# A change to a kernel

A Trainium2 kernel in raw Bass. Each change is traced through the code before it is run; then its result is given, and at the end why.

## The inputs

From the reference program:

~~~python
kernel_name = 'mk_audio_tower_d1_tok_audfeat256_r4_fec024'
~~~

The reference program's inputs, by name, type and shape:

~~~text
x: float32 [64, 125, 16]
L0_tok_W: float32 [64, 256]
L0_tok_b: float32 [64]
L0_tok_gamma: float32 [64]
L0_tok_beta: float32 [64]
L0_attn_Wq: float32 [64, 512]
L0_attn_Wk: float32 [64, 512]
L0_attn_Wv: float32 [64, 512]
L0_attn_Wo: float32 [512, 64]
L0_ffn_gate_w: float32 [64, 16]
L0_ffn_gate_b: float32 [16]
L0_ffn_w1: float32 [16, 64, 128]
L0_ffn_b1: float32 [16, 128]
L0_ffn_w2: float32 [16, 128, 64]
L0_ffn_b2: float32 [16, 64]
L0_ffn_gamma: float32 [64]
L0_ffn_beta: float32 [64]
~~~

## The kernel

This version passes the check below. Parts that the changes do not touch are left out, as marked.

~~~python
from contextlib import ExitStack
import concourse.bass as bass
from concourse import mybir
B, S, FEAT = 64, 125, 16
PATCH, STRIDE = 16, 8
P = (S - PATCH) // STRIDE + 1
D, H, E, F = 64, 8, 16, 128
C = STRIDE * FEAT
Q = P + PATCH // STRIDE - 1
TOK = B * P
T = 112
NT = TOK // T
BT = T // P
HALVES = 2
TH = NT // HALVES
N = TH * T
QUADS = 4
W = T // QUADS
PAD = 32
HP = H // 2
EP = E // 2
EPS = 1e-5
APART = -2.0 ** 100
ROWS = 6 * D + 2 * E + E + EP
def audio_tower(nc, x_in, first_in, rows_in, attn_in, w1_in, w2_in, gate_in, sel_in, out):
    F32, F32R = mybir.dt.float32, mybir.dt.float32r
    ALU, ACT, AX = mybir.AluOpType, mybir.ActivationFunctionType, mybir.AxisListType
    ctx = ExitStack()
    with ctx:
        def sb(name, shape, dt=F32):
            return ctx.enter_context(nc.sbuf_tensor(name, shape, dt))
        def sem(name):
            return ctx.enter_context(nc.semaphore(name))
        def f32(ap):
            return ap.bitcast(F32)
        first = sb("first", [128, 2 * D + 128])
        tokwT = first[:, 0:2 * D].rearrange("p (c d) -> p c d", d=D)
        ident = first[:, 2 * D:2 * D + 128]
        rows = sb("rows", [128, ROWS])
        tokb, tokg, tokbe, ffng, ffnbe = (rows[0:T, i * D:(i + 1) * D] for i in range(5))
        gateb, ids = rows[0:T, 5 * D:5 * D + E], rows[0:T, 5 * D + E:5 * D + 2 * E]
        idup, b12T = rows[:, 5 * D + 2 * E:6 * D + 2 * E], rows[:, 6 * D + 2 * E:]
        attn_w = sb("attn_w", [128, HP * (128 + D + 128 + D)])
        wqT = attn_w[:, 0:HP * 128].rearrange("p (a n) -> p a n", n=128)
        wkT = attn_w[:, HP * 128:HP * 192].rearrange("p (a n) -> p a n", n=D)
        wvT = attn_w[:, HP * 192:HP * 320].rearrange("p (a n) -> p a n", n=128)
        wo_sb = attn_w[:, HP * 320:HP * 384].rearrange("p (a n) -> p a n", n=D)
        gw_raw = sb("gw_raw", [128, E])
        w1_raw = sb("w1_raw", [128, E, F])
        w2_sb = sb("w2_sb", [128, E, D])
        sel_raw = sb("sel_raw", [2 * E, EP * 128 + 128 + N])
        sel = sb("sel", [2 * E, EP * 128], F32R)
        apart_j, apart_i = sb("apart_j", [2, 128], F32R), sb("apart_i", [2, N], F32R)
        fold = sb("fold", [128, 2, D], F32R)
        a_hi, a_lo = sb("a_hi", [128, HP, 2, D], F32R), sb("a_lo", [128, HP, 2, D], F32R)
        b_hi, b_lo = sb("b_hi", [128, HP, 2, D], F32R), sb("b_lo", [128, HP, 2, D], F32R)
        gw_hi, gw_lo = sb("gw_hi", [128, E], F32R), sb("gw_lo", [128, E], F32R)
        w1_hi, w1_lo = sb("w1_hi", [128, E, F], F32R), sb("w1_lo", [128, E, F], F32R)
        xT = sb("xT", [128, HALVES, 2, N])
# ... lines 60 to 64 left out
        xn = sb("xn", [T, NT, D])
        dev = sb("dev", [T, NT, D])
        xn2 = sb("xn2", [T, NT, D])
# ... lines 68 to 70 left out
        stack = sb("stack", [T, NT, 2, D], F32R)
        stack2 = sb("stack2", [T, NT, 2, D], F32R)
# ... lines 73 to 98 left out
        acc = xT_flat[:, 2 * N:4 * N].rearrange("p (i n) -> p i n", n=N)
        bank = [ctx.enter_context(nc.psum_tensor(f"bank{i}", [128, 512], F32)) for i in range(8)]
        ld_x = [sem(f"ld_x{i}") for i in range(HALVES)]
        ld_first, ld_rows, ld_attn, ld_gw, ld_w1, ld_w2, ld_sel = (
            sem(n) for n in ("ld_first", "ld_rows", "ld_attn", "ld_gw", "ld_w1", "ld_w2", "ld_sel"))
        stored = sem("stored")
        (pe_y, pe_a, pe_b, pe_xs, pe_xff, pe_t, pe_u, pe_s, pe_av, pe_oT, pe_xs2, pe_lg, pe_gT, pe_z, pe_g, pe_o,
         pe_fin) = (sem(n) for n in (
# ... lines 107 to 118 left out
        pool_pads, pool_bd, pool_half, pool_rstd, pool_w1, pool_acc, pool_h1b = (
            sem(n) for n in ("pool_pads", "pool_bd", "pool_half", "pool_rstd", "pool_w1", "pool_acc", "pool_h1b"))
        block = ctx.enter_context(nc.Block())
        def tiles(h):
            return range(h * TH, (h + 1) * TH)
        def half(ap, h):
            return ap[:, h * TH:(h + 1) * TH, :]
        STEPS = [(h, p) for h in range(HALVES) for p in range(EP)]
        @block.sync
        def _(sp):
            for h in range(HALVES):
                sp.dma_start(xT[:, h, :, :], x_in[h]).then_inc(ld_x[h], 16)
            sp.dma_start(attn_w[:, :], attn_in).then_inc(ld_attn, 16)
            sp.dma_start(w1_raw[:, :, :], w1_in).then_inc(ld_w1, 16)
            sp.dma_start(w2_sb[:, :, :], w2_in).then_inc(ld_w2, 16)
            ov = out.rearrange("b p d -> (b p) d").rearrange("(t p) d -> p t d", p=T)
            for h in range(HALVES):
                sp.wait_ge(dve_out, h + 1)
                sp.dma_start(ov[:, h * TH:(h + 1) * TH, :], half(res, h)).then_inc(stored, 16)
            sp.wait_ge(stored, 16 * HALVES)
        @block.gpsimd
        def _(pool):
            nc.gpsimd.memset(mhalf[:, :], -0.5).then_inc(pool_half, 1)
            nc.gpsimd.memset(f32(xs[:, :, :]), 0.0).then_inc(pool_pads, 1)
            nc.gpsimd.memset(bd[:, 0, :, :, :, :], 0.0).then_inc(pool_bd, 1)
            def inverse_root(n, h, count):
                pool.wait_ge(dve_var, count)
                nc.gpsimd.tensor_tensor(rstd[:, n, h * TH:(h + 1) * TH], var[:, n, h * TH:(h + 1) * TH],
                                        mhalf[:, h * TH:(h + 1) * TH], ALU.pow).then_inc(pool_rstd, 1)
            pool.wait_ge(pool_half, 1)
            for n in range(2):
                for h in range(HALVES):
                    inverse_root(n, h, 2 * n + h + 1)
            pool.wait_ge(act_w1, 1)
            for c in range(8):
                r = slice(c * E // 8, (c + 1) * E // 8)
                nc.gpsimd.tensor_tensor(w1_lo[:, r, :], w1_raw[:, r, :], f32(w1_hi[:, r, :]),
                                        ALU.subtract).then_inc(pool_w1, 1)
            for h in range(HALVES):
                inverse_root(2, h, 4 + h + 1)
            for h in range(HALVES):
                pool.wait_ge(dve_h1, h + 1)
                nc.gpsimd.tensor_tensor(half(h1b, h), half(h1, h), ffnbe.unsqueeze(1).broadcast_to([T, TH, D]),
                                        ALU.add).then_inc(pool_h1b, 1)
            for k, (h, p) in enumerate(STEPS):
                if 0 < p < EP - 1:
                    pool.wait_ge(dve_part, k + 1)
                    if p > 1:
                        pool.wait_ge(pool_acc, h * (EP - 2) + p - 1)
                    nc.gpsimd.tensor_tensor(acc[:, h, :], acc[:, h, :], part[:, k % 2, :],
                                            ALU.add).then_inc(pool_acc, 1)
                if h == 1 and p == 2:
                    inverse_root(3, 0, 7)
            inverse_root(3, 1, 8)
        @block.scalar
        def _(act):
            act.dma_start(first[:, :], first_in).then_inc(ld_first, 16)
            act.dma_start(rows[:, :], rows_in).then_inc(ld_rows, 16)
            act.dma_start(gw_raw[:, :], gate_in).then_inc(ld_gw, 16)
            act.dma_start(sel_raw[:, :], sel_in).then_inc(ld_sel, 16)
            act.wait_ge(dve_idle, 1)
            nc.scalar.activation(warm[:, :], idle[:, 0:1], ACT.Sigmoid)
            act.wait_ge(ld_sel, 16)
            nc.scalar.copy(apart_j[:, :], sel_raw[0:2, EP * 128:EP * 128 + 128])
            nc.scalar.copy(apart_i[:, :], sel_raw[0:2, EP * 128 + 128:])
            nc.scalar.copy(sel[:, :], sel_raw[:, 0:EP * 128]).then_inc(act_sel, 1)
            act.wait_ge(ld_gw, 16)
            nc.scalar.copy(gw_hi[:, :], gw_raw[:, :]).then_inc(act_gw, 1)
            for par, bk in enumerate((7, 0)):
                act.wait_ge(pe_a, par + 1)
                nc.scalar.copy(a_hi[:, :, par, :], bank[bk][:, 0:HP * D].rearrange("p (a d) -> p a d", d=D)
                               ).then_inc(act_a, 1)
            for par, bk in enumerate((1, 6)):
                act.wait_ge(pe_b, par + 1)
                nc.scalar.copy(b_hi[:, :, par, :], bank[bk][:, 0:HP * D].rearrange("p (a d) -> p a d", d=D)
                               ).then_inc(act_b, 1)
            def high_part(dst, src, ready, signal, h):
                act.wait_ge(ready, h + 1)
                nc.scalar.copy(dst[:, h * TH:(h + 1) * TH, 0, :], half(src, h)).then_inc(signal, 1)
            high_part(stack, xn, dve_xn, act_hi, 0)
            act.wait_ge(ld_w1, 16)
            nc.scalar.copy(w1_hi[:, :, :], w1_raw[:, :, :]).then_inc(act_w1, 1)
            high_part(stack, xn, dve_xn, act_hi, 1)
            T_BANK = ((0, 1, 6, 7), (6, 7, 3, 5))
            U_BANK = ((2, 3, 4, 5), (2, 4, 6, 7))
            S_BANK = ((0, 1), (1, 3))
            def move_xs(h):
                act.wait_ge(pool_pads, 1)
                act.wait_ge(pe_xs, h + 1)
                nc.scalar.copy(xs[:, h * TH * QUADS:(h + 1) * TH * QUADS, 0:W],
                               bank[2][:, 0:N].rearrange("p (q w) -> p q w", w=W)).then_inc(act_xs, 1)
            def move_t(h):
                for p in (0, 2):
                    act.wait_ge(pe_t, HP * h + p + 1)
                    nc.scalar.copy(tT[:, p, h * N:(h + 1) * N], bank[T_BANK[h][p]][:, 0:N]).then_inc(act_t, 1)
            def move_u(h):
                for i in (0, 2):
                    act.wait_ge(pe_u, TH * h + i + 1)
                    nc.scalar.copy(u[:, h * TH + i, :], bank[U_BANK[h][i]][:, :]).then_inc(act_u, 1)
            def sigmoids(h):
                for par in range(2):
                    act.wait_ge(pe_s, 2 * h + par + 1)
                    nc.scalar.activation(att[:, h, :, par * 2 * HP:(par + 1) * 2 * HP, :],
                                         bank[S_BANK[h][par]][:, 0:N].rearrange("p (c a w) -> p c a w", a=2 * HP, w=W),
                                         ACT.Sigmoid, scale=float(D) ** 0.5).then_inc(act_sig, 1)
            def expand(h):
                act.wait_ge(act_sig, 2 * h + 2)
                if h == 0:
                    act.wait_ge(pool_bd, 1)
                else:
                    act.wait_ge(dve_zero, 1)
                for tp in range(TH // 2):
                    for q in (0, 1):
                        r = slice(q * PAD, (q + 1) * PAD)
                        nc.scalar.copy(bd[r, h, tp, :, q, :], att[r, h, tp, :, :]).then_inc(act_bd, 1)
            def move_av(h):
                act.wait_ge(pe_av, h + 1)
                nc.scalar.activation(oT[:, h, :], bank[h][:, 0:TH // 2 * T], ACT.Relu).then_inc(act_oT, 1)
            def move_xs2(h):
                act.wait_ge(pe_xs2, h + 1)
                nc.scalar.copy(xs2[:, h * N:(h + 1) * N], bank[(0, 7)[h]][:, 0:N]).then_inc(act_xs2, 1)
            def gate_weights(h):
                act.wait_ge(dve_gap, h + 1)
                nc.scalar.activation(gap[:, h, 1, :], gap[:, h, 0, :], ACT.Sigmoid, scale=-1.0)
                nc.scalar.activation(gap[:, h, 2, :], gap[:, h, 0, :], ACT.Sigmoid).then_inc(act_top, 1)
            move_xs(0)
            move_t(0)
            move_u(0)
            move_xs(1)
            sigmoids(0)
            expand(0)
            move_t(1)
            move_u(1)
            move_av(0)
            sigmoids(1)
            expand(1)
            def move_gT(h):
                act.wait_ge(pe_gT, h + 1)
                nc.scalar.copy(gT[:, h * N:(h + 1) * N], bank[(6, 7)[h]][0:2 * E, 0:N]).then_inc(act_gT, 1)
            def hidden(k):
                h, p = STEPS[k]
                act.wait_ge(pe_z, 2 * k + 1)
                if k >= 2:
                    act.wait_ge(pe_o, k - 1)
                nc.scalar.activation(h1e[:, k % 2, 0, :], bank[2 * (k % 2)][:, 0:N], ACT.Relu,
                                     bias=b12T[:, 2 * p:2 * p + 1]).then_inc(act_z, 1)
            def move_gates(k):
                act.wait_ge(pe_g, k + 1)
                if k >= 2:
                    act.wait_ge(dve_part, k - 1)
                nc.scalar.copy(gbc[:, k % 2, :], bank[6][:, 0:N]).then_inc(act_g, 1)
            high_part(stack2, xn2, dve_xn2, act_hi2, 0)
            move_av(1)
            move_xs2(0)
            hidden(0)
            gate_weights(0)
            high_part(stack2, xn2, dve_xn2, act_hi2, 1)
            hidden(1)
            move_gT(0)
            move_gates(0)
            move_xs2(1)
            for k in range(2, len(STEPS)):
                hidden(k)
                move_gates(k - 1)
                if k == 4:
                    gate_weights(1)
                if k == 6:
                    move_gT(1)
            move_gates(len(STEPS) - 1)
        @block.vector
        def _(dve):
            made = [0]
            def link(ins):
                made[0] += 1
                ins.then_inc(dve_link, 1)
                dve.wait_ge(dve_link, made[0])
            def bcast(row):
                return row.unsqueeze(1).broadcast_to([T, TH, row.shape[-1]])
            def wide(col, n):
                return col.unsqueeze(2).broadcast_to([T, TH, n])
            def statistics(n, src, h, gamma=None):
# ... lines 300 to 305 left out
                nc.vector.tensor_scalar(var[:, n, h * TH:(h + 1) * TH], mv[:, n, h * TH:(h + 1) * TH, 1], EPS, None,
                                        ALU.add).then_inc(dve_var, 1)
                last = nc.vector.tensor_tensor(half(dev, h), half(src, h),
                                               wide(mv[:, n, h * TH:(h + 1) * TH, 0], D), ALU.subtract)
                if gamma is not None:
                    link(last)
                    last = nc.vector.tensor_tensor(half(dev, h), half(dev, h), bcast(gamma), ALU.mult)
                link(last)
            def normalise(n, dst, h):
                dve.wait_ge(pool_rstd, 2 * n + h + 1)
                return nc.vector.tensor_tensor(half(dst, h), half(dev, h),
                                               wide(rstd[:, n, h * TH:(h + 1) * TH], D), ALU.mult)
            nc.vector.memset(idle[:, :].bitcast(mybir.dt.uint32), 0).then_inc(dve_idle, 1)
            nc.vector.memset(bd[:, 1, :, :, :, :], 0.0).then_inc(dve_zero, 1)
            dve.wait_ge(ld_rows, 16)
            nc.vector.tensor_copy(fold[:, :, :], idup.unsqueeze(1).broadcast_to([128, 2, D])).then_inc(dve_fold, 1)
            def embed(h):
                dve.wait_ge(pe_y, h + 1)
                nc.vector.tensor_tensor(half(yb, h), bank[2 + h][0:T, 0:TH * D].rearrange("p (t d) -> p t d", d=D),
                                        bcast(tokb), ALU.add).then_inc(dve_y, 1)
                dve.wait_ge(dve_y, h + 1)
                statistics(0, yb, h, gamma=tokg)
            def embed_norm(h):
                link(normalise(0, h0, h))
                link(nc.vector.tensor_tensor(half(h0, h), half(h0, h), bcast(tokbe), ALU.add))
                statistics(1, h0, h)
            embed(0)
            embed(1)
            embed_norm(0)
            embed_norm(1)
            for par, bk in enumerate((7, 0)):
                dve.wait_ge(act_a, par + 1)
                nc.vector.tensor_tensor(a_lo[:, :, par, :], bank[bk][:, 0:HP * D].rearrange("p (a d) -> p a d", d=D),
                                        f32(a_hi[:, :, par, :]), ALU.subtract).then_inc(dve_a, 1)
            for h in range(HALVES):
                normalise(1, xn, h).then_inc(dve_xn, 1)
                if h == 0:
                    for par, bk in enumerate((1, 6)):
                        dve.wait_ge(act_b, par + 1)
                        nc.vector.tensor_tensor(b_lo[:, :, par, :],
                                                bank[bk][:, 0:HP * D].rearrange("p (a d) -> p a d", d=D),
                                                f32(b_hi[:, :, par, :]), ALU.subtract).then_inc(dve_b, 1)
                dve.wait_ge(act_hi, h + 1)
                dve.wait_ge(dve_xn, h + 1)
                nc.vector.tensor_tensor(stack[:, h * TH:(h + 1) * TH, 1, :], half(xn, h),
                                        f32(stack[:, h * TH:(h + 1) * TH, 0, :]), ALU.subtract).then_inc(dve_lo, 1)
            T_BANK = ((0, 1, 6, 7), (6, 7, 3, 5))
            U_BANK = ((2, 3, 4, 5), (2, 4, 6, 7))
            def move_xff(h):
                dve.wait_ge(pe_xff, h + 1)
                nc.vector.tensor_copy(xff[:, h * TH * QUADS:(h + 1) * TH * QUADS, :],
                                      bank[4][:, :]).then_inc(dve_xff, 1)
            def move_t(h):
                for p in (1, 3):
                    dve.wait_ge(pe_t, HP * h + p + 1)
                    nc.vector.tensor_copy(tT[:, p, h * N:(h + 1) * N], bank[T_BANK[h][p]][:, 0:N]).then_inc(dve_t, 1)
            def move_u(h):
                for i in (1, 3):
                    dve.wait_ge(pe_u, TH * h + i + 1)
                    nc.vector.tensor_copy(u[:, h * TH + i, :], bank[U_BANK[h][i]][:, :]).then_inc(dve_u, 1)
            def expand(h):
                dve.wait_ge(act_sig, 2 * h + 2)
                if h == 0:
                    dve.wait_ge(pool_bd, 1)
                for tp in range(TH // 2):
                    for q in (2, 3):
                        r = slice(q * PAD, (q + 1) * PAD)
                        nc.vector.tensor_copy(bd[r, h, tp, :, q, :], att[r, h, tp, :, :]).then_inc(dve_bd, 1)
            def residual(h):
                dve.wait_ge(pe_oT, h + 1)
                nc.vector.tensor_tensor(half(h1, h), bank[(5, 7)[h]][0:T, 0:TH * D].rearrange("p (t d) -> p t d", d=D),
                                        half(h0, h), ALU.add).then_inc(dve_h1, 1)
                dve.wait_ge(dve_h1, h + 1)
                statistics(2, h1, h)
            def second_norm(h):
                normalise(2, xn2, h).then_inc(dve_xn2, 1)
            def low_part(h):
                dve.wait_ge(act_hi2, h + 1)
                dve.wait_ge(dve_xn2, h + 1)
                nc.vector.tensor_tensor(stack2[:, h * TH:(h + 1) * TH, 1, :], half(xn2, h),
                                        f32(stack2[:, h * TH:(h + 1) * TH, 0, :]), ALU.subtract).then_inc(dve_lo2, 1)
            def gates(h):
                dve.wait_ge(pe_lg, h + 1)
                nc.vector.tensor_tensor(lg[:, h, :, :], bank[(6, 7)[h]][0:T, 0:TH * E].rearrange(
                    "p (t e) -> p t e", e=E), bcast(gateb), ALU.add).then_inc(dve_lg, 1)
                dve.wait_ge(dve_lg, h + 1)
                for i in range(TH):
                    last = nc.vector.max(top8[:, h, i, :], lg[:, h, i, :])
                link(last)
                nc.vector.tensor_tensor(gap[:, h, 0, :], top8[:, h, :, 1], top8[:, h, :, 0],
                                        ALU.subtract).then_inc(dve_gap, 1)
                for i in range(TH):
                    last = nc.vector.max_index(at8[:, h, i, :], top8[:, h, i, :], lg[:, h, i, :])
                link(last)
            def spread_gates(h):
                nc.vector.tensor_tensor(one1[:, h, :, :], bcast(ids), wide(at8[:, h, :, 0], E), ALU.is_equal)
                link(nc.vector.tensor_tensor(one2[:, h, :, :], bcast(ids), wide(at8[:, h, :, 1], E), ALU.is_equal))
                dve.wait_ge(act_top, h + 1)
                nc.vector.tensor_tensor(one1[:, h, :, :], one1[:, h, :, :], wide(gap[:, h, 1, :], E), ALU.mult)
                link(nc.vector.tensor_tensor(one2[:, h, :, :], one2[:, h, :, :], wide(gap[:, h, 2, :], E), ALU.mult))
                link(nc.vector.tensor_tensor(g[:, h, :, :], one1[:, h, :, :], one2[:, h, :, :], ALU.add))
                link(nc.vector.tensor_copy(gs[:, h, :, 0:E], g[:, h, :, :]))
                nc.vector.tensor_tensor(gs[:, h, :, E:2 * E], g[:, h, :, :], f32(gs[:, h, :, 0:E]),
                                        ALU.subtract).then_inc(dve_gate, 1)
# ... lines 410 to 424 left out
            def hidden(k):
                h, p = STEPS[k]
                dve.wait_ge(pe_z, 2 * k + 2)
                if k >= 2:
                    dve.wait_ge(pe_o, k - 1)
                nc.vector.tensor_scalar(h1e[:, k % 2, 1, :], bank[2 * (k % 2) + 1][:, 0:N],
                                        b12T[:, 2 * p + 1:2 * p + 2], 0.0, ALU.add, ALU.max).then_inc(dve_z, 1)
# ... lines 432 to 436 left out
            def finish(h):
                link(normalise(3, y2, h))
                dve.wait_ge(pool_h1b, h + 1)
                nc.vector.tensor_tensor(half(res, h), half(y2, h), half(h1b, h), ALU.add).then_inc(dve_out, 1)
            move_t(0)
            move_xff(0)
            move_u(0)
            expand(0)
            move_t(1)
            move_xff(1)
            move_u(1)
            dve.wait_ge(act_gw, 1)
            nc.vector.tensor_tensor(gw_lo[:, :], gw_raw[:, :], f32(gw_hi[:, :]), ALU.subtract).then_inc(dve_gw, 1)
            residual(0)
            expand(1)
            second_norm(0)
            low_part(0)
            residual(1)
            gates(0)
            hidden(0)
            second_norm(1)
            spread_gates(0)
            hidden(1)
            low_part(1)
            gated(0)
            for k in range(2, len(STEPS)):
                hidden(k)
                gated(k - 1)
                if k == 3:
                    gates(1)
                if k == 5:
                    spread_gates(1)
                if k == EP + 1:
                    finish_statistics(0)
# ... lines 471 to 476 left out
        def _(pe):
            mm = nc.tensor.matmul
            def keep_warm(n):
                for _ in range(n):
                    mm(bank[5][:, :], idle[:, 0:128], idle[:, :], start=True, stop=True)
            pe.wait_ge(dve_idle, 1)
            keep_warm(8)
            pe.wait_ge(ld_first, 16)
            for h in range(HALVES):
                pe.wait_ge(ld_x[h], 16)
                for i in range(TH):
                    for c in range(2):
                        last = mm(bank[2 + h][0:T, i * D:(i + 1) * D], xT[:, h, c, i * T:(i + 1) * T],
                                  tokwT[:, c, :], start=(c == 0), stop=(c == 1))
                last.then_inc(pe_y, 1)
            pe.wait_ge(ld_attn, 16)
            for par, bk in enumerate((7, 0)):
                r = slice(par * D, (par + 1) * D)
                for p in range(HP):
                    last = mm(bank[bk][:, p * D:(p + 1) * D], wqT[r, p, :], wkT[r, p, :], start=True, stop=True)
                last.then_inc(pe_a, 1)
            for par, bk in enumerate((1, 6)):
                r = slice(par * D, (par + 1) * D)
                for p in range(HP):
                    last = mm(bank[bk][:, p * D:(p + 1) * D], wvT[r, p, :], wo_sb[r, p, :], start=True, stop=True)
                last.then_inc(pe_b, 1)
            def features_first(h):
                pe.wait_ge(dve_lo, h + 1)
                for i, t in enumerate(tiles(h)):
                    last = nc.tensor.transpose(bank[2][:, i * T:(i + 1) * T], f32(stack[:, t, :, :]),
                                               ident[0:T, 0:T])
                last.then_inc(pe_xs, 1)
            def rejoin(h):
                mm(bank[4][:, :], fold[:, :, :], xs[:, h * TH * QUADS:(h + 1) * TH * QUADS, :],
                   start=True, stop=True).then_inc(pe_xff, 1)
            def queries(h, p, bk):
                rhs = xs[:, h * TH * QUADS:(h + 1) * TH * QUADS, 0:W]
                mm(bank[bk][:, 0:N], a_hi[:, p, :, :], rhs, start=True, stop=False)
                mm(bank[bk][:, 0:N], a_lo[:, p, :, :], rhs, start=False, stop=True).then_inc(pe_t, 1)
            def values(t, bk):
                lhs = xs[:, t * QUADS:(t + 1) * QUADS, :]
                mm(bank[bk][:, :], lhs, b_hi[:, :, :, :], start=True, stop=False)
                mm(bank[bk][:, :], lhs, b_lo[:, :, :, :], start=False, stop=True).then_inc(pe_u, 1)
# ... lines 520 to 543 left out
            def tokens_first(h, bk):
                pe.wait_ge(act_oT, h + 1)
                for tp in range(TH // 2):
                    last = nc.tensor.transpose(bank[bk][0:T, tp * 128:(tp + 1) * 128],
                                               oT[:, h, tp * T:(tp + 1) * T], ident)
                last.then_inc(pe_oT, 1)
            def features_first2(h, bk):
# ... lines 551 to 554 left out
                last.then_inc(pe_xs2, 1)
            def gate_logits(h, bk):
                pe.wait_ge(act_xs2, h + 1)
                for i, t in enumerate(tiles(h)):
                    for w, first in ((gw_hi, True), (gw_lo, False)):
                        last = mm(bank[bk][0:T, i * E:(i + 1) * E], xs2[:, t * T:(t + 1) * T], w[:, :],
                                  start=first, stop=not first)
                last.then_inc(pe_lg, 1)
            keep_warm(20)
            pe.wait_ge(dve_y, 2)
            features_first(0)
            pe.wait_ge(dve_a, 2)
            pe.wait_ge(dve_b, 2)
            pe.wait_ge(act_xs, 1)
            for p, bk in enumerate((0, 1, 6, 7)):
                queries(0, p, bk)
            pe.wait_ge(dve_fold, 1)
            rejoin(0)
            pe.wait_ge(dve_xff, 1)
            for i, bk in enumerate((2, 3, 4, 5)):
                values(i, bk)
            pe.wait_ge(act_u, 2)
            features_first(1)
            pe.wait_ge(act_t, 2)
            pe.wait_ge(dve_t, 2)
            pe.wait_ge(act_sel, 1)
            scores(0, (0, 1))
            pe.wait_ge(dve_u, 2)
            pe.wait_ge(act_xs, 2)
            for p, bk in enumerate((6, 7, 3, 5)):
                queries(1, p, bk)
# ... lines 586 to 591 left out
                values(TH + i, bk)
            pe.wait_ge(act_t, 4)
            pe.wait_ge(dve_t, 4)
            scores(1, (1, 3))
            tokens_first(0, 5)
            pe.wait_ge(act_u, 4)
            pe.wait_ge(dve_u, 4)
            attend(1)
            features_first2(0, 0)
            pe.wait_ge(dve_gw, 1)
            gate_logits(0, 6)
            def layer1(k):
                h, p = STEPS[k]
                if k >= 2:
                    pe.wait_ge(act_z, k - 1)
                    pe.wait_ge(dve_z, k - 1)
                for i in range(2):
                    z = bank[2 * (k % 2) + i][:, 0:N]
                    rhs = xs2[:, h * N:(h + 1) * N]
                    mm(z, w1_hi[:, 2 * p + i, :], rhs, start=True, stop=False)
                    mm(z, w1_lo[:, 2 * p + i, :], rhs, start=False, stop=True).then_inc(pe_z, 1)
            def spread(k):
                h, p = STEPS[k]
                pe.wait_ge(act_gT, h + 1)
                if k:
                    pe.wait_ge(act_g, k)
                mm(bank[6][:, 0:N], sel[:, p * 128:(p + 1) * 128], gT[:, h * N:(h + 1) * N],
                   start=True, stop=True).then_inc(pe_g, 1)
            def layer2(k):
                h, p = STEPS[k]
                pe.wait_ge(act_z, k + 1)
                pe.wait_ge(dve_z, k + 1)
                if k >= 2:
                    pe.wait_ge(dve_part, k - 1)
                for i in range(2):
                    last = mm(bank[4 + k % 2][i * D:(i + 1) * D, 0:N], w2_sb[:, 2 * p + i, :], h1e[:, k % 2, i, :],
                              start=True, stop=True)
                last.then_inc(pe_o, 1)
            def gates_first(h, bk):
                pe.wait_ge(dve_gate, h + 1)
                for i in range(TH):
                    last = nc.tensor.transpose(bank[bk][0:2 * E, i * T:(i + 1) * T], f32(gs[:, h, i, :]),
                                               ident[0:T, 0:T])
                last.then_inc(pe_gT, 1)
            def collect(h):
# ... lines 637 to 643 left out
                last.then_inc(pe_fin, 1)
            pe.wait_ge(pool_w1, 8)
            pe.wait_ge(act_oT, 2)
            layer1(0)
            tokens_first(1, 7)
            layer1(1)
            pe.wait_ge(ld_w2, 16)
            layer2(0)
            gates_first(0, 6)
            spread(0)
            pe.wait_ge(dve_h1, 2)
            features_first2(1, 7)
            for k in range(2, len(STEPS)):
                layer1(k)
                if k == 2:
                    gate_logits(1, 7)
                if k == EP - 2:
                    gates_first(1, 7)
                layer2(k - 1)
                spread(k - 1)
                if k == EP + 1:
                    pe.wait_ge(act_gT, 2)
                    collect(0)
            layer2(len(STEPS) - 1)
            spread(len(STEPS) - 1)
            pe.wait_ge(dve_var, 7)
            collect(1)
def kernel(**inputs):
    import numpy as _np
# ... lines 673 to 676 left out
    f4 = _np.float32
    def spread_rows(a, n=128):
        return _np.broadcast_to(a[None, :], (n, a.shape[0]))
    def by_pair(a):
        return a.reshape(-1, D, HP, 2).transpose(3, 1, 2, 0).reshape(128, HP, -1)
    rows = v["x"].reshape(B, S * FEAT)[:, :Q * C].reshape(B, Q, C)
    patches = _np.stack([rows[:, c:c + P] for c in range(2)])
    x_in = patches.reshape(2, HALVES, N, C).transpose(1, 3, 0, 2)
    first = _np.concatenate([v["tok_W"].reshape(D, 2, C).transpose(2, 1, 0).reshape(C, 2 * D),
                             _np.eye(128, dtype=f4)], axis=1)
    idup = _np.tile(_np.eye(D, dtype=f4), (2, 1))
    b2_pairs = v["ffn_b2"].reshape(EP, 2 * D).T
    rows_in = _np.concatenate(
        [spread_rows(v[n]) for n in ("tok_b", "tok_gamma", "tok_beta", "ffn_gamma", "ffn_beta", "ffn_gate_b")]
        + [spread_rows(_np.arange(E, dtype=f4)), idup, v["ffn_b1"].T, b2_pairs], axis=1)
    attn = [_np.tile(by_pair(v["attn_Wq"]), (1, 1, 2)), by_pair(v["attn_Wk"]),
            _np.tile(by_pair(v["attn_Wv"]), (1, 1, 2)),
            v["attn_Wo"].reshape(D, HP, 2, D).transpose(2, 0, 1, 3).reshape(128, HP, D)]
    attn_in = _np.concatenate([a.reshape(128, -1) for a in attn], axis=1)
    w1_in = _np.tile(v["ffn_w1"].transpose(1, 0, 2), (2, 1, 1))
    w2_in = v["ffn_w2"].transpose(1, 0, 2)
    gate_in = _np.tile(v["ffn_gate_w"], (2, 1))
    sel_in = _np.zeros((2 * E, EP * 128 + 128 + N), f4)
# ... lines 700 to 704 left out
    sel_in[0:2, EP * 128 + 128:] = _np.where(i // P == clip, 0.0, APART)
    nc = _bacc.Bacc("TRN2", target_bir_lowering=False, num_devices=1)
    arrays, args = {}, []
    for name, a in (("x", x_in), ("first", first), ("rows", rows_in), ("attn", attn_in), ("w1", w1_in),
                    ("w2", w2_in), ("gate", gate_in), ("sel", sel_in)):
        a = _np.ascontiguousarray(a)
        arrays[f"in_{name}_dram"] = a
        args.append(nc.dram_tensor(f"in_{name}_dram", a.shape, _mybir.dt.from_np(a.dtype), kind="ExternalInput").ap())
    out = nc.dram_tensor("out_dram", (B, P, D), _mybir.dt.float32, kind="ExternalOutput").ap()
# ... lines 714 to 717 left out
~~~

## The check

Each version is built for the chip and then run in the instruction-level simulator with its race detector on. The run must end, and the outputs must be finite and agree with the reference within bounds. A version can fail by a data race, a semaphore race, a deadlock, NaN or inf, wrong values, a read of memory that it has not written, or a refusal by the build. The simulator fills memory that was never written with NaN and refuses most reads of bytes that still belong to an earlier tile. The race detector takes semaphore waits and drains, with what follows from them, as order. Queue order serves between TensorE's matmuls and transposes, except in the row-tile case below; on another engine it does not order a compute instruction's write after an earlier compute instruction's read, whatever the distance. It also counts as data races, when nothing orders them, two engines on one PSUM bank and 32-partition quadrant, reads included; two matmuls from different row tiles of one tiling mode into one bank and quadrant; and two Pool instructions in which different Q7 cores both read or both write the same 16 partitions, the cores being counted from each operand's start partition. A wait on an engine's compute instruction covers its earlier compute instructions. Most reads of SBUF or PSUM bytes last written under another tensor's name are refused, padding included.

## Change 1, to the kernel above

~~~diff
--- before.py
+++ after.py
@@ -22,7 +22,7 @@
 EPS = 1e-5
 APART = -2.0 ** 100
 ROWS = 6 * D + 2 * E + E + EP
-def audio_tower(nc, x_in, first_in, rows_in, attn_in, w1_in, w2_in, gate_in, sel_in, out):
+def audio_tower(nc, x_in, first_in, rows_in, qk_in, vo_in, w1_in, w2_in, gate_in, sel_in, out):
     F32, F32R = mybir.dt.float32, mybir.dt.float32r
     ALU, ACT, AX = mybir.AluOpType, mybir.ActivationFunctionType, mybir.AxisListType
     ctx = ExitStack()
@@ -40,11 +40,8 @@
         tokb, tokg, tokbe, ffng, ffnbe = (rows[0:T, i * D:(i + 1) * D] for i in range(5))
         gateb, ids = rows[0:T, 5 * D:5 * D + E], rows[0:T, 5 * D + E:5 * D + 2 * E]
         idup, b12T = rows[:, 5 * D + 2 * E:6 * D + 2 * E], rows[:, 6 * D + 2 * E:]
-        attn_w = sb("attn_w", [128, HP * (128 + D + 128 + D)])
-        wqT = attn_w[:, 0:HP * 128].rearrange("p (a n) -> p a n", n=128)
-        wkT = attn_w[:, HP * 128:HP * 192].rearrange("p (a n) -> p a n", n=D)
-        wvT = attn_w[:, HP * 192:HP * 320].rearrange("p (a n) -> p a n", n=128)
-        wo_sb = attn_w[:, HP * 320:HP * 384].rearrange("p (a n) -> p a n", n=D)
+        qk_w = sb("qk_w", [128, 2, HP, 128])
+        vo_w = sb("vo_w", [128, 2, HP, 128])
         gw_raw = sb("gw_raw", [128, E])
         w1_raw = sb("w1_raw", [128, E, F])
         w2_sb = sb("w2_sb", [128, E, D])
@@ -99,8 +96,8 @@
         acc = xT_flat[:, 2 * N:4 * N].rearrange("p (i n) -> p i n", n=N)
         bank = [ctx.enter_context(nc.psum_tensor(f"bank{i}", [128, 512], F32)) for i in range(8)]
         ld_x = [sem(f"ld_x{i}") for i in range(HALVES)]
-        ld_first, ld_rows, ld_attn, ld_gw, ld_w1, ld_w2, ld_sel = (
-            sem(n) for n in ("ld_first", "ld_rows", "ld_attn", "ld_gw", "ld_w1", "ld_w2", "ld_sel"))
+        ld_first, ld_rows, ld_qk, ld_vo, ld_gw, ld_w1, ld_w2, ld_sel = (
+            sem(n) for n in ("ld_first", "ld_rows", "ld_qk", "ld_vo", "ld_gw", "ld_w1", "ld_w2", "ld_sel"))
         stored = sem("stored")
         (pe_y, pe_a, pe_b, pe_xs, pe_xff, pe_t, pe_u, pe_s, pe_av, pe_oT, pe_xs2, pe_lg, pe_gT, pe_z, pe_g, pe_o,
          pe_fin) = (sem(n) for n in (
@@ -126,9 +123,10 @@
         STEPS = [(h, p) for h in range(HALVES) for p in range(EP)]
         @block.sync
         def _(sp):
-            for h in range(HALVES):
-                sp.dma_start(xT[:, h, :, :], x_in[h]).then_inc(ld_x[h], 16)
-            sp.dma_start(attn_w[:, :], attn_in).then_inc(ld_attn, 16)
+            sp.dma_start(xT[:, 0, :, :], x_in[0]).then_inc(ld_x[0], 16)
+            sp.dma_start(qk_w[:, :, :, :], qk_in).then_inc(ld_qk, 16)
+            sp.dma_start(xT[:, 1, :, :], x_in[1]).then_inc(ld_x[1], 16)
+            sp.dma_start(vo_w[:, :, :, :], vo_in).then_inc(ld_vo, 16)
             sp.dma_start(w1_raw[:, :, :], w1_in).then_inc(ld_w1, 16)
             sp.dma_start(w2_sb[:, :, :], w2_in).then_inc(ld_w2, 16)
             ov = out.rearrange("b p d -> (b p) d").rearrange("(t p) d -> p t d", p=T)
@@ -146,16 +144,22 @@
                 nc.gpsimd.tensor_tensor(rstd[:, n, h * TH:(h + 1) * TH], var[:, n, h * TH:(h + 1) * TH],
                                         mhalf[:, h * TH:(h + 1) * TH], ALU.pow).then_inc(pool_rstd, 1)
             pool.wait_ge(pool_half, 1)
-            for n in range(2):
-                for h in range(HALVES):
-                    inverse_root(n, h, 2 * n + h + 1)
+            w1_chunks = iter(range(8))
+            def w1_low(n):
+                for c, _ in zip(w1_chunks, range(n)):
+                    r = slice(c * E // 8, (c + 1) * E // 8)
+                    nc.gpsimd.tensor_tensor(w1_lo[:, r, :], w1_raw[:, r, :], f32(w1_hi[:, r, :]),
+                                            ALU.subtract).then_inc(pool_w1, 1)
+            inverse_root(0, 0, 1)
+            inverse_root(1, 0, 2)
             pool.wait_ge(act_w1, 1)
-            for c in range(8):
-                r = slice(c * E // 8, (c + 1) * E // 8)
-                nc.gpsimd.tensor_tensor(w1_lo[:, r, :], w1_raw[:, r, :], f32(w1_hi[:, r, :]),
-                                        ALU.subtract).then_inc(pool_w1, 1)
-            for h in range(HALVES):
-                inverse_root(2, h, 4 + h + 1)
+            w1_low(1)
+            inverse_root(0, 1, 3)
+            w1_low(1)
+            inverse_root(1, 1, 4)
+            w1_low(6)
+            inverse_root(2, 0, 5)
+            inverse_root(2, 1, 6)
             for h in range(HALVES):
                 pool.wait_ge(dve_h1, h + 1)
                 nc.gpsimd.tensor_tensor(half(h1b, h), half(h1, h), ffnbe.unsqueeze(1).broadcast_to([T, TH, D]),
@@ -178,29 +182,24 @@
             act.dma_start(sel_raw[:, :], sel_in).then_inc(ld_sel, 16)
             act.wait_ge(dve_idle, 1)
             nc.scalar.activation(warm[:, :], idle[:, 0:1], ACT.Sigmoid)
-            act.wait_ge(ld_sel, 16)
-            nc.scalar.copy(apart_j[:, :], sel_raw[0:2, EP * 128:EP * 128 + 128])
-            nc.scalar.copy(apart_i[:, :], sel_raw[0:2, EP * 128 + 128:])
-            nc.scalar.copy(sel[:, :], sel_raw[:, 0:EP * 128]).then_inc(act_sel, 1)
+            def folded_high(dst, bk, ready, signal):
+                act.wait_ge(ready, 1)
+                nc.scalar.copy(dst[:, :, :, :], bank[bk][:, :]).then_inc(signal, 1)
+            folded_high(a_hi, 7, pe_a, act_a)
+            act.wait_ge(ld_w1, 16)
+            nc.scalar.copy(w1_hi[:, :, :], w1_raw[:, :, :]).then_inc(act_w1, 1)
+            folded_high(b_hi, 6, pe_b, act_b)
             act.wait_ge(ld_gw, 16)
             nc.scalar.copy(gw_hi[:, :], gw_raw[:, :]).then_inc(act_gw, 1)
-            for par, bk in enumerate((7, 0)):
-                act.wait_ge(pe_a, par + 1)
-                nc.scalar.copy(a_hi[:, :, par, :], bank[bk][:, 0:HP * D].rearrange("p (a d) -> p a d", d=D)
-                               ).then_inc(act_a, 1)
-            for par, bk in enumerate((1, 6)):
-                act.wait_ge(pe_b, par + 1)
-                nc.scalar.copy(b_hi[:, :, par, :], bank[bk][:, 0:HP * D].rearrange("p (a d) -> p a d", d=D)
-                               ).then_inc(act_b, 1)
             def high_part(dst, src, ready, signal, h):
                 act.wait_ge(ready, h + 1)
                 nc.scalar.copy(dst[:, h * TH:(h + 1) * TH, 0, :], half(src, h)).then_inc(signal, 1)
             high_part(stack, xn, dve_xn, act_hi, 0)
-            act.wait_ge(ld_w1, 16)
-            nc.scalar.copy(w1_hi[:, :, :], w1_raw[:, :, :]).then_inc(act_w1, 1)
-            high_part(stack, xn, dve_xn, act_hi, 1)
-            T_BANK = ((0, 1, 6, 7), (6, 7, 3, 5))
-            U_BANK = ((2, 3, 4, 5), (2, 4, 6, 7))
+            act.wait_ge(ld_sel, 16)
+            nc.scalar.copy(apart_j[:, :], sel_raw[0:2, EP * 128:EP * 128 + 128])
+            nc.scalar.copy(apart_i[:, :], sel_raw[0:2, EP * 128 + 128:]).then_inc(act_sel, 1)
+            T_BANK = ((0, 1, 7, 6), (6, 7, 3, 5))
+            U_BANK = ((2, 3, 5, 4), (2, 4, 6, 7))
             S_BANK = ((0, 1), (1, 3))
             def move_xs(h):
                 act.wait_ge(pool_pads, 1)
@@ -244,12 +243,13 @@
             move_xs(0)
             move_t(0)
             move_u(0)
+            high_part(stack, xn, dve_xn, act_hi, 1)
             move_xs(1)
             sigmoids(0)
             expand(0)
             move_t(1)
+            move_av(0)
             move_u(1)
-            move_av(0)
             sigmoids(1)
             expand(1)
             def move_gT(h):
@@ -270,17 +270,20 @@
             high_part(stack2, xn2, dve_xn2, act_hi2, 0)
             move_av(1)
             move_xs2(0)
+            nc.scalar.copy(sel[:, :], sel_raw[:, 0:EP * 128]).then_inc(act_sel, 1)
             hidden(0)
             gate_weights(0)
-            high_part(stack2, xn2, dve_xn2, act_hi2, 1)
             hidden(1)
             move_gT(0)
             move_gates(0)
+            high_part(stack2, xn2, dve_xn2, act_hi2, 1)
+            hidden(2)
+            move_gates(1)
             move_xs2(1)
-            for k in range(2, len(STEPS)):
+            for k in range(3, len(STEPS)):
                 hidden(k)
                 move_gates(k - 1)
-                if k == 4:
+                if k == 5:
                     gate_weights(1)
                 if k == 6:
                     move_gT(1)
@@ -329,28 +332,25 @@
                 link(normalise(0, h0, h))
                 link(nc.vector.tensor_tensor(half(h0, h), half(h0, h), bcast(tokbe), ALU.add))
                 statistics(1, h0, h)
+            def folded_low(lo, hi, bk, ready, signal):
+                dve.wait_ge(ready, 1)
+                nc.vector.tensor_tensor(lo[:, :, :, :], bank[bk][:, :], f32(hi[:, :, :, :]),
+                                        ALU.subtract).then_inc(signal, 1)
+            def low(dst, src, high, ready, signal, h):
+                dve.wait_ge(high, h + 1)
+                dve.wait_ge(ready, h + 1)
+                nc.vector.tensor_tensor(dst[:, h * TH:(h + 1) * TH, 1, :], half(src, h),
+                                        f32(dst[:, h * TH:(h + 1) * TH, 0, :]), ALU.subtract).then_inc(signal, 1)
             embed(0)
+            embed_norm(0)
+            folded_low(a_lo, a_hi, 7, act_a, dve_a)
+            normalise(1, xn, 0).then_inc(dve_xn, 1)
             embed(1)
-            embed_norm(0)
+            low(stack, xn, act_hi, dve_xn, dve_lo, 0)
+            folded_low(b_lo, b_hi, 6, act_b, dve_b)
             embed_norm(1)
-            for par, bk in enumerate((7, 0)):
-                dve.wait_ge(act_a, par + 1)
-                nc.vector.tensor_tensor(a_lo[:, :, par, :], bank[bk][:, 0:HP * D].rearrange("p (a d) -> p a d", d=D),
-                                        f32(a_hi[:, :, par, :]), ALU.subtract).then_inc(dve_a, 1)
-            for h in range(HALVES):
-                normalise(1, xn, h).then_inc(dve_xn, 1)
-                if h == 0:
-                    for par, bk in enumerate((1, 6)):
-                        dve.wait_ge(act_b, par + 1)
-                        nc.vector.tensor_tensor(b_lo[:, :, par, :],
-                                                bank[bk][:, 0:HP * D].rearrange("p (a d) -> p a d", d=D),
-                                                f32(b_hi[:, :, par, :]), ALU.subtract).then_inc(dve_b, 1)
-                dve.wait_ge(act_hi, h + 1)
-                dve.wait_ge(dve_xn, h + 1)
-                nc.vector.tensor_tensor(stack[:, h * TH:(h + 1) * TH, 1, :], half(xn, h),
-                                        f32(stack[:, h * TH:(h + 1) * TH, 0, :]), ALU.subtract).then_inc(dve_lo, 1)
-            T_BANK = ((0, 1, 6, 7), (6, 7, 3, 5))
-            U_BANK = ((2, 3, 4, 5), (2, 4, 6, 7))
+            T_BANK = ((0, 1, 7, 6), (6, 7, 3, 5))
+            U_BANK = ((2, 3, 5, 4), (2, 4, 6, 7))
             def move_xff(h):
                 dve.wait_ge(pe_xff, h + 1)
                 nc.vector.tensor_copy(xff[:, h * TH * QUADS:(h + 1) * TH * QUADS, :],
@@ -379,11 +379,6 @@
                 statistics(2, h1, h)
             def second_norm(h):
                 normalise(2, xn2, h).then_inc(dve_xn2, 1)
-            def low_part(h):
-                dve.wait_ge(act_hi2, h + 1)
-                dve.wait_ge(dve_xn2, h + 1)
-                nc.vector.tensor_tensor(stack2[:, h * TH:(h + 1) * TH, 1, :], half(xn2, h),
-                                        f32(stack2[:, h * TH:(h + 1) * TH, 0, :]), ALU.subtract).then_inc(dve_lo2, 1)
             def gates(h):
                 dve.wait_ge(pe_lg, h + 1)
                 nc.vector.tensor_tensor(lg[:, h, :, :], bank[(6, 7)[h]][0:T, 0:TH * E].rearrange(
@@ -440,31 +435,35 @@
                 nc.vector.tensor_tensor(half(res, h), half(y2, h), half(h1b, h), ALU.add).then_inc(dve_out, 1)
             move_t(0)
             move_xff(0)
+            normalise(1, xn, 1).then_inc(dve_xn, 1)
             move_u(0)
+            low(stack, xn, act_hi, dve_xn, dve_lo, 1)
             expand(0)
             move_t(1)
             move_xff(1)
-            move_u(1)
             dve.wait_ge(act_gw, 1)
             nc.vector.tensor_tensor(gw_lo[:, :], gw_raw[:, :], f32(gw_hi[:, :]), ALU.subtract).then_inc(dve_gw, 1)
+            move_u(1)
             residual(0)
             expand(1)
             second_norm(0)
-            low_part(0)
-            residual(1)
+            low(stack2, xn2, act_hi2, dve_xn2, dve_lo2, 0)
             gates(0)
             hidden(0)
-            second_norm(1)
             spread_gates(0)
             hidden(1)
-            low_part(1)
+            residual(1)
             gated(0)
-            for k in range(2, len(STEPS)):
+            second_norm(1)
+            hidden(2)
+            low(stack2, xn2, act_hi2, dve_xn2, dve_lo2, 1)
+            gated(1)
+            for k in range(3, len(STEPS)):
                 hidden(k)
                 gated(k - 1)
-                if k == 3:
+                if k == 4:
                     gates(1)
-                if k == 5:
+                if k == 6:
                     spread_gates(1)
                 if k == EP + 1:
                     finish_statistics(0)
@@ -480,26 +479,24 @@
                 for _ in range(n):
                     mm(bank[5][:, :], idle[:, 0:128], idle[:, :], start=True, stop=True)
             pe.wait_ge(dve_idle, 1)
-            keep_warm(8)
+            keep_warm(5)
             pe.wait_ge(ld_first, 16)
-            for h in range(HALVES):
+            def embed(h):
                 pe.wait_ge(ld_x[h], 16)
                 for i in range(TH):
                     for c in range(2):
                         last = mm(bank[2 + h][0:T, i * D:(i + 1) * D], xT[:, h, c, i * T:(i + 1) * T],
                                   tokwT[:, c, :], start=(c == 0), stop=(c == 1))
                 last.then_inc(pe_y, 1)
-            pe.wait_ge(ld_attn, 16)
-            for par, bk in enumerate((7, 0)):
-                r = slice(par * D, (par + 1) * D)
+            def fold_weights(w, bk, loaded, signal):
+                pe.wait_ge(loaded, 16)
                 for p in range(HP):
-                    last = mm(bank[bk][:, p * D:(p + 1) * D], wqT[r, p, :], wkT[r, p, :], start=True, stop=True)
-                last.then_inc(pe_a, 1)
-            for par, bk in enumerate((1, 6)):
-                r = slice(par * D, (par + 1) * D)
-                for p in range(HP):
-                    last = mm(bank[bk][:, p * D:(p + 1) * D], wvT[r, p, :], wo_sb[r, p, :], start=True, stop=True)
-                last.then_inc(pe_b, 1)
+                    last = mm(bank[bk][:, p * 128:(p + 1) * 128], w[:, 0, p, :], w[:, 1, p, :], start=True, stop=True)
+                last.then_inc(signal, 1)
+            embed(0)
+            fold_weights(qk_w, 7, ld_qk, pe_a)
+            embed(1)
+            fold_weights(vo_w, 6, ld_vo, pe_b)
             def features_first(h):
                 pe.wait_ge(dve_lo, h + 1)
                 for i, t in enumerate(tiles(h)):
@@ -560,25 +557,30 @@
                         last = mm(bank[bk][0:T, i * E:(i + 1) * E], xs2[:, t * T:(t + 1) * T], w[:, :],
                                   start=first, stop=not first)
                 last.then_inc(pe_lg, 1)
-            keep_warm(20)
-            pe.wait_ge(dve_y, 2)
+            keep_warm(4)
+            pe.wait_ge(dve_y, 1)
             features_first(0)
-            pe.wait_ge(dve_a, 2)
-            pe.wait_ge(dve_b, 2)
+            pe.wait_ge(dve_a, 1)
             pe.wait_ge(act_xs, 1)
-            for p, bk in enumerate((0, 1, 6, 7)):
-                queries(0, p, bk)
+            queries(0, 0, 0)
+            queries(0, 1, 1)
+            queries(0, 2, 7)
             pe.wait_ge(dve_fold, 1)
             rejoin(0)
+            pe.wait_ge(dve_b, 1)
+            queries(0, 3, 6)
+            pe.wait_ge(dve_y, 2)
+            for i, bk in ((0, 2), (1, 3), (2, 5)):
+                values(i, bk)
             pe.wait_ge(dve_xff, 1)
-            for i, bk in enumerate((2, 3, 4, 5)):
-                values(i, bk)
-            pe.wait_ge(act_u, 2)
-            features_first(1)
+            values(3, 4)
             pe.wait_ge(act_t, 2)
             pe.wait_ge(dve_t, 2)
             pe.wait_ge(act_sel, 1)
             scores(0, (0, 1))
+            pe.wait_ge(act_u, 1)
+            features_first(1)
+            pe.wait_ge(act_u, 2)
             pe.wait_ge(dve_u, 2)
             pe.wait_ge(act_xs, 2)
             for p, bk in enumerate((6, 7, 3, 5)):
@@ -592,8 +594,8 @@
                 values(TH + i, bk)
             pe.wait_ge(act_t, 4)
             pe.wait_ge(dve_t, 4)
+            tokens_first(0, 5)
             scores(1, (1, 3))
-            tokens_first(0, 5)
             pe.wait_ge(act_u, 4)
             pe.wait_ge(dve_u, 4)
             attend(1)
@@ -649,14 +651,20 @@
             layer1(1)
             pe.wait_ge(ld_w2, 16)
             layer2(0)
+            layer1(2)
             gates_first(0, 6)
+            layer2(1)
+            pe.wait_ge(act_sel, 2)
             spread(0)
+            layer1(3)
             pe.wait_ge(dve_h1, 2)
             features_first2(1, 7)
-            for k in range(2, len(STEPS)):
+            spread(1)
+            layer2(2)
+            gate_logits(1, 7)
+            spread(2)
+            for k in range(4, len(STEPS)):
                 layer1(k)
-                if k == 2:
-                    gate_logits(1, 7)
                 if k == EP - 2:
                     gates_first(1, 7)
                 layer2(k - 1)
@@ -689,10 +697,14 @@
     rows_in = _np.concatenate(
         [spread_rows(v[n]) for n in ("tok_b", "tok_gamma", "tok_beta", "ffn_gamma", "ffn_beta", "ffn_gate_b")]
         + [spread_rows(_np.arange(E, dtype=f4)), idup, v["ffn_b1"].T, b2_pairs], axis=1)
-    attn = [_np.tile(by_pair(v["attn_Wq"]), (1, 1, 2)), by_pair(v["attn_Wk"]),
-            _np.tile(by_pair(v["attn_Wv"]), (1, 1, 2)),
-            v["attn_Wo"].reshape(D, HP, 2, D).transpose(2, 0, 1, 3).reshape(128, HP, D)]
-    attn_in = _np.concatenate([a.reshape(128, -1) for a in attn], axis=1)
+    def block_diagonal(a):
+        out = _np.zeros((2, D, HP, 2, D), f4)
+        for par in range(2):
+            out[par, :, :, par, :] = a.reshape(2, D, HP, D)[par]
+        return out.reshape(128, HP, 128)
+    wo = v["attn_Wo"].reshape(D, HP, 2, D).transpose(2, 0, 1, 3).reshape(128, HP, D)
+    qk_in = _np.stack([_np.tile(by_pair(v["attn_Wq"]), (1, 1, 2)), block_diagonal(by_pair(v["attn_Wk"]))], axis=1)
+    vo_in = _np.stack([_np.tile(by_pair(v["attn_Wv"]), (1, 1, 2)), block_diagonal(wo)], axis=1)
     w1_in = _np.tile(v["ffn_w1"].transpose(1, 0, 2), (2, 1, 1))
     w2_in = v["ffn_w2"].transpose(1, 0, 2)
     gate_in = _np.tile(v["ffn_gate_w"], (2, 1))
@@ -705,7 +717,7 @@
     sel_in[0:2, EP * 128 + 128:] = _np.where(i // P == clip, 0.0, APART)
     nc = _bacc.Bacc("TRN2", target_bir_lowering=False, num_devices=1)
     arrays, args = {}, []
-    for name, a in (("x", x_in), ("first", first), ("rows", rows_in), ("attn", attn_in), ("w1", w1_in),
+    for name, a in (("x", x_in), ("first", first), ("rows", rows_in), ("qk", qk_in), ("vo", vo_in), ("w1", w1_in),
                     ("w2", w2_in), ("gate", gate_in), ("sel", sel_in)):
         a = _np.ascontiguousarray(a)
         arrays[f"in_{name}_dram"] = a
~~~

### Trace

**Step 1. Hunks in order.**
- Signature and tensors: `attn_in`/`attn_w` become `qk_in`/`vo_in`, `qk_w`/`vo_w`, each `[128, 2, HP, 128]`.
- Semaphores: `ld_attn` becomes `ld_qk` and `ld_vo`.
- SP: load order x0, qk, x1, vo.
- Pool: `inverse_root` calls reordered to (0,0), (1,0), (0,1), (1,1), with `w1_low` chunks between; `pool_w1` and `pool_rstd` touched.
- ACT head: `folded_high` on banks 7 and 6; `w1_hi` earlier; `sel` copy moved later, so `act_sel` reaches 2; `T_BANK[0]`, `U_BANK[0]` changed.
- ACT middle and tail: `high_part(…, 1)`, `move_av(0)`, `hidden(2)`, `gate_weights(1)` moved.
- DVE head: `folded_low`, `low`; order `embed(0)`, `embed_norm(0)`, `folded_low(a)`, `normalise(1, xn, 0)`, `embed(1)`, and so on.
- DVE tail: xn half 1, `residual(1)`, `second_norm(1)`, `hidden(2)` moved.
- PE: `embed` and `fold_weights` interleaved, K=128 folds into banks 7 and 6; queries, values, features, layers reordered.
- Host: block-diagonal Wk and Wo, new argument names.

**Step 2. Folded weights: do the values and layout agree?** The sizes are HP=4, D=64. `fold_weights` writes `bank[bk][:, p*128:(p+1)*128]` with K=128 partitions. `block_diagonal` puts rows of parity `par` only in columns `par*64..par*64+63`. Column p*128+par*64+d therefore sums only over the 64 rows of that parity, which is what the two old 64-row matmuls gave, and matches `a_hi [128, HP, 2, D]` read flat. Four pieces of 128 columns fill 512 fp32, one 2 KiB bank. The host stack on axis 1 gives [128, 2, 4, 128], equal to `qk_w`. Space per partition: `attn_w` held 4·384=1536 floats, the two new tensors 2·1024=2048, so 2 KiB more.

**Step 3. Are the new operands legal?** `folded_high` copies `bank[bk][:, :]` [128,512] into a four-dimensional `dst` with the same 512 elements per partition. `move_xff` likewise copies flat `bank[4][:, :]` into a three-dimensional slice. `folded_low` does this in a `tensor_tensor`, with one PSUM input, `bank[bk]`, and one SBUF input, `f32(hi)`. The Trainium skill's PSUM page allows VectorE at most one tensor input from PSUM, so that rule holds. Whether the builder insists on equal dimension lists for `tensor_tensor` is not shown; a small risk stays open.

**Step 4. PE head and banks.** `embed(0)` writes bank 2, qk bank 7, `embed(1)` bank 3, vo bank 6, `keep_warm` bank 5. `pe_a` and `pe_b` each reach 1, and `folded_high` waits for 1. ACT reads bank 7 after `pe_a`; DVE reads it after `act_a`; PE rewrites it in `queries(0, 2, 7)` after `dve_a >= 1`. Bank 6 is rewritten after `dve_b >= 1`. Bank 2 is rewritten by `features_first(0)` after `dve_y >= 1`, bank 3 by `values(1, 3)` after `dve_y >= 2`. These orders are closed by those waits.

**Step 5. DVE head against Pool: do the `pool_rstd` counts still match?** `normalise`, which no hunk touches, has `dve.wait_ge(pool_rstd, 2 * n + h + 1)`. That number assumes production order (0,0), (0,1), (1,0), (1,1). The new Pool order is (0,0), (1,0), (0,1), (1,1), so (1,0) is the second increment, not the third.

DVE by hand:
- `embed(0)`: `statistics(0, yb, 0)` raises `dve_var` to 1.
- `embed_norm(0)`: `normalise(0, h0, 0)` waits `pool_rstd >= 1`; then `statistics(1, h0, 0)` raises `dve_var` to 2.
- `folded_low(a_lo, a_hi, 7, act_a, dve_a)` waits `act_a >= 1`.
- `normalise(1, xn, 0)` waits `pool_rstd >= 2*1+0+1 = 3`.
- Only after it comes `embed(1)`, whose `statistics(0, yb, 1)` raises `dve_var` to 3.

Pool by hand:
- `pool_half`, set by its own memset, reaches 1.
- `inverse_root(0, 0, 1)`: `dve_var >= 1` is met, `pool_rstd` becomes 1.
- `inverse_root(1, 0, 2)`: `dve_var >= 2` is met, `pool_rstd` becomes 2.
- `act_w1 >= 1`, then `w1_low(1)`.
- `inverse_root(0, 1, 3)` waits `dve_var >= 3`.

So DVE stands at `pool_rstd >= 3` with the value 2, and Pool stands at `dve_var >= 3` with the value 2. Each increment lies behind the other's wait.

**Step 6. Can another increment free them?** `pool_rstd` is raised only inside `inverse_root`, all on Pool. `dve_var` is raised by `statistics` on the printed line, once per call. Lines 300 to 305 of `statistics` are left out, but `inverse_root(n, h, 2 * n + h + 1)` in the passing kernel fits one increment per call. `finish_statistics` is partly left out, yet it is called by DVE far behind the stuck wait. ACT and PE raise neither semaphore. The cycle stands.

**Step 7. Is the stuck point reached at all?** `act_a` needs ACT's `folded_high(a_hi, 7, …)`, whose waits are `dve_idle` (DVE's first memset) and `pe_a`. PE reaches `pe_a` after `ld_first`, `ld_x[0]`, `ld_qk`, all loads issued with no wait in front. `act_w1` needs only `ld_w1` after that. ACT then copies `b_hi` and `gw_hi` and stops at `dve_xn >= 1`, which the stuck `normalise` would give. PE stops at `dve_lo >= 1` in `features_first(0)`. SP stops at `dve_out`. Nobody is left to move.

**Step 8. Remaining places.** `T_BANK[0] = (0, 1, 7, 6)` matches queries p=2 on bank 7 and p=3 on bank 6; `U_BANK[0] = (2, 3, 5, 4)` matches values i=2 on 5, i=3 on 4. `act_sel` 1 covers both apart copies, and `act_sel >= 2` stands before `spread(0)`. `features_first(1)` rewrites bank 2 after `act_u >= 1`, the reader of that bank. `w1_low(1)`, `(1)`, `(6)` total 8 chunks: in `zip(w1_chunks, range(n))` the chunk iterator is advanced before `range` ends, so each of the first two calls loses one chunk at exhaustion. The first call takes 0 and drops 1; the second takes 2 and drops 3; the third takes 4 to 7 and ends. That issues 6 subtractions, leaves w1_lo chunks 1 and 3 unwritten, and PE's `pe.wait_ge(pool_w1, 8)` would never be met. This is a second hang, later than the first.

**Step 9. Weighing.** The cycle between DVE's `pool_rstd >= 3` and Pool's `dve_var >= 3` holds on every schedule and comes early, ahead of any use of the reordered second half. The short `pool_w1` count of 6 against 8 would hang the run as well. A refusal over operand shapes in `folded_low` is only a possibility. The forecast is a deadlock.

Verdict before the run: it deadlocks (chance of passing: 2 in 100).

### Result

The version deadlocked.

~~~text
DeadlockException: Deadlock detected!
simulate(): machine quiescent with 40 timeline(s) still parked — deadlock:
  core 0 I-147: parked on SemWait { wait: SyncWait { sync_type: semaphore, id: 151, ant_name: Some("dve_xn"), wait_mode: sem_ge_imm, wait_value: Some(1), wait_reg: None }, receive_overhead_ns: 8 }
  core 0 I-355: parked on SemWait { wait: SyncWait { sync_type: semaphore, id: 173, ant_name: Some("pool_rstd"), wait_mode: sem_ge_imm, wait_value: Some(3), wait_reg: None }, receive_overhead_ns: 7 }
[cut]
~~~

## Trying a fix

Step 5's cycle: `I-355` is DVE at `pool_rstd` 3; `I-147`, at `dve_xn` 1, fits ACT in step 7. Step 8's chunk loss follows. Likely third: DVE's `gated(5)` needs `layer2(5)`, queued behind `gates_first(1, 7)`, which needs the later `spread_gates(1)`. The list is cut.

~~~diff
--- before.py
+++ after.py
@@ -147,5 +147,5 @@
             w1_chunks = iter(range(8))
             def w1_low(n):
-                for c, _ in zip(w1_chunks, range(n)):
+                for _, c in zip(range(n), w1_chunks):
                     r = slice(c * E // 8, (c + 1) * E // 8)
                     nc.gpsimd.tensor_tensor(w1_lo[:, r, :], w1_raw[:, r, :], f32(w1_hi[:, r, :]),
@@ -316,5 +316,5 @@
                 link(last)
             def normalise(n, dst, h):
-                dve.wait_ge(pool_rstd, 2 * n + h + 1)
+                dve.wait_ge(pool_rstd, (2 * h + n if n < 2 else 2 * n + h) + 1)
                 return nc.vector.tensor_tensor(half(dst, h), half(dev, h),
                                                wide(rstd[:, n, h * TH:(h + 1) * TH], D), ALU.mult)
@@ -464,5 +464,5 @@
                 if k == 4:
                     gates(1)
-                if k == 6:
+                if k == 5:
                     spread_gates(1)
                 if k == EP + 1:
~~~

The waits become 1, 2, 3, 4 in Pool's new order and stay 5 to 8 for the later norms. With `range` first, the calls take 1, 1 and 6 chunks, so `pool_w1` reaches 8. At `k == 5`, `spread_gates(1)` needs only `act_top` 2, which ACT raises after `move_gates(4)`, before PE's `gates_first(1, 7)`. No space is added. The left-out bank waits, written for the old order, remain the main risk. Chance of passing: 85 in 100.

The patched version passed the check.

The run bears out the three hunks together; none was tested alone, and the patched version was not run on a chip. The patch cures the cycle by matching DVE's counts to Pool's new order, adding no wait. The third hunk rests on a guess at the left-out `gated`. It takes back the move of `spread_gates(1)` to `k == 6`; PE's `gates_first(1, 7)` at `EP - 1` would be another place.

## Why change 1 failed

The deciding rule comes from the code: a counting wait must name at least the position at which its producer signals, and no increment that itself needs the waiter to go on. In the passing kernel Pool ran n by n, h by h, and `embed(1)` preceded `embed_norm(0)`, so the formula in `normalise` fitted.

A chip would hang too: the two engine queues wait on each other's semaphores, and the Trainium skill's page on debugging hangs names unsatisfiable semaphore waits as a cause.

The trace in hindsight. The forecast of a deadlock was right. Step 5 decided it, with step 6 ruling out another source.

Step 8's second fault recounts correctly: chunks 0, 2, 4, 5, 6, 7 are six against `pool_w1` 8. The patched version lacks it, having `zip(range(n), w1_chunks)`. The first run stopped before it could show.

Step 8 did not test `gates_first(1, 7)`. At `k == 6` it waits for `dve_gate` 2, but DVE calls `spread_gates(1)` only after `gated(5)`, while `layer2(5)` and `spread(5)` stand behind it on PE. That is likely a third hang (`gated` is left out, and no run tested it alone); the patched version moves `spread_gates(1)` back to `k == 5`.

Step 6 leaned on the partly hidden `statistics`. It also calls `finish_statistics` partly left out, but the whole definition is left out, and only a call is printed; that call does come behind the stuck wait. Step 3's shape doubt is settled: the build accepted the operands.

To carry over. When a change reorders the producers on a counting semaphore, recompute every consumer's wait value from the new order, including closed formulas in helpers that the diff leaves alone, and check whether the increment waited for lies behind the waiter itself.
